# A change to a kernel

A Trainium2 kernel in raw Bass. Each change is traced through the code before it is run; then its result is given, and at the end why.

## The inputs

The reference program's inputs, by name, type and shape:

~~~text
r_dense_x: float32 [2048, 128]
ids: int32 [2048, 26]
tbl_0: float32 [1250, 128]
tbl_1: float32 [125000, 128]
tbl_2: float32 [1000, 128]
tbl_3: float32 [1000, 128]
tbl_4: float32 [12500, 128]
tbl_5: float32 [1250, 128]
tbl_6: float32 [12500, 128]
tbl_7: float32 [12500, 128]
tbl_8: float32 [1250, 128]
tbl_9: float32 [1250, 128]
tbl_10: float32 [12500, 128]
tbl_11: float32 [12500, 128]
tbl_12: float32 [1250, 128]
tbl_13: float32 [12500, 128]
tbl_14: float32 [1000, 128]
tbl_15: float32 [1000, 128]
tbl_16: float32 [12500, 128]
tbl_17: float32 [1000, 128]
tbl_18: float32 [12500, 128]
tbl_19: float32 [1250, 128]
tbl_20: float32 [1250, 128]
tbl_21: float32 [1250, 128]
tbl_22: float32 [1000, 128]
tbl_23: float32 [1000, 128]
tbl_24: float32 [1250, 128]
tbl_25: float32 [1000, 128]
W_top1: float32 [479, 512]
b_top1: float32 [512]
W_top2: float32 [512, 256]
b_top2: float32 [256]
W_top3: float32 [256, 1]
~~~

## The kernel

This version passes the check below.

~~~python
from contextlib import ExitStack
import numpy as np
import concourse.bass as bass
from concourse import mybir
F32 = mybir.dt.float32
F32R = mybir.dt.float32r
I32 = mybir.dt.int32
ALU = mybir.AluOpType
ACT = mybir.ActivationFunctionType
P = 128
D = 128
TABLES = 26
F = TABLES + 1
FPAD = 32
HID1, HID2 = 512, 256
HALF = 2 * P
KEPT = 7
CHUNKS, VROWS = 8, 125
PAIRS = [range(n, min(n + 2, KEPT)) for n in range(0, KEPT, 2)]
GATHERED = TABLES - KEPT
GROUPS = [range(f, min(f + 4, GATHERED)) for f in range(0, GATHERED, 4)]
TURNS = len(GROUPS)
Z_COLS = [(1, 8), (9, 6), (15, 6), (21, 6)]
Z_WIDTH = 8
GROUP = 4
BATCH = 8
BATCHES = P // GROUP // BATCH
RECTS = [(0, 2, 3, 5), (0, 5, 3, 8), (1, 0, 3, 11), (1, 3, 3, 14), (2, 0, 3, 18), (2, 3, 3, 20),
         (3, 0, 3, 24), (3, 3, 3, 26), (0, 0, 2, 2)]
RECT_AT = [sum(r[3] for r in RECTS[:n]) for n in range(len(RECTS))]
ZP_CHUNKS = 4
HALF_USES = [("pair", 0), ("pair", 1), ("tile 0", 0), ("tile 0", 1), ("pair", 2), ("tile 0", 2),
             ("tile 0", 3), ("pair", 3), ("tile 0", 4)] + [("tile 1", n) for n in range(TURNS)]
MLP_OUTS = HID1 // P + HID2 // P + 1
def turn_use(r, n):
    return len(HALF_USES) * (r // 2) + HALF_USES.index((f"tile {r % 2}", n))
def pair_use(a, p):
    return len(HALF_USES) * a + HALF_USES.index(("pair", p))
def share(a, tile):
    return (a, slice(0, HALF)) if tile is None else (a + tile, slice(P * tile, P * (tile + 1)))
def bass_dlrm_tower(nc, dense_t, ids_gathered, ids_kept, gathered, kept, w1, b1, w2, b2, w3, out):
    B = ids_gathered.shape[0]
    LOOPS = B // P // 4
    with ExitStack() as ctx:
        def sb(name, shape, dt=F32):
            return ctx.enter_context(nc.sbuf_tensor(name, shape, dt))
        def pb(name, shape):
            return ctx.enter_context(nc.psum_tensor(name, shape, F32))
        def sem(name):
            return ctx.enter_context(nc.semaphore(name))
        ident = sb("ident", [P, P])
        nought, turnstile = sb("nought", [P, 1]), sb("turnstile", [P, 4])
        row_int, row_no = sb("row_int", [P, CHUNKS], I32), sb("row_no", [P, CHUNKS])
        table_hi = sb("table_hi", [VROWS, KEPT, CHUNKS, D], F32R)
        table_lo = sb("table_lo", [VROWS, KEPT, CHUNKS, D], F32R)
        ids_now = sb("ids_now", [P, 4, GATHERED], I32)
        rows = sb("rows", [P, 2, GATHERED, D])
        ids_row = sb("ids_row", [P, KEPT, HALF], I32)
        hot = sb("hot", [P, 2, CHUNKS, HALF], F32R)
        stage = sb("stage", [P, KEPT + 1, HALF])
        feat = [sb(f"feat{i}", [P, P, FPAD]) for i in range(2)]
        z = [sb(f"z{i}", [P, Z_WIDTH, HALF]) for i in range(2)]
        zp = sb("zp", [P, ZP_CHUNKS, HALF])
        zp_hi = sb("zp_hi", [P, ZP_CHUNKS, HALF], F32R)
        zp_lo = sb("zp_lo", [P, ZP_CHUNKS, HALF], F32R)
        w1_hi, w1_lo = (sb(f"w1_{x}", [P, ZP_CHUNKS, HID1], F32R) for x in ("hi", "lo"))
        w2_hi, w2_lo = (sb(f"w2_{x}", [P, HID1 // P, HID2], F32R) for x in ("hi", "lo"))
        w3_sb = sb("w3_sb", [P, HID2 // P])
        b1_sb = sb("b1_sb", [P, HID1 // P])
        b2_sb = sb("b2_sb", [P, HID2 // P])
        hid1 = sb("hid1", [P, HID1 // P, HALF])
        hid1_hi = sb("hid1_hi", [P, HID1 // P, HALF], F32R)
        hid1_lo = sb("hid1_lo", [P, HID1 // P, HALF], F32R)
        hid2 = sb("hid2", [P, HID2 // P, HALF])
        y = sb("y", [1, HALF])
        ps_feat = [pb(f"ps_feat{i}", [P, 512]) for i in range(2)]
        ps_gram = [pb(f"ps_gram{i}", [P, BATCH, P]) for i in range(2)]
        ps_mlp = [pb(f"ps_mlp{i}", [P, 512]) for i in range(2)]
        constants_set = sem("constants_set")
        ident_ready = sem("ident_ready")
        row_no_ready = sem("row_no_ready")
        pads_ready = sem("pads_ready")
        weights_landed = sem("weights_landed")
        table_landed = [sem(f"table_landed{n}") for n in range(KEPT)]
        hi_ready, lo_ready = sem("hi_ready"), sem("lo_ready")
        ids_landed = [sem(f"ids_landed{r}") for r in range(4)]
        rows_landed = [[sem(f"rows_landed{r}_{n}") for n in range(TURNS)] for r in range(4)]
        passed = sem("passed")
        ids_row_landed = sem("ids_row_landed")
        ids_last_landed = sem("ids_last_landed")
        dense_landed = sem("dense_landed")
        hot_built = sem("hot_built")
        hot_used = sem("hot_used")
        turned = sem("turned")
        emptied = [sem("emptied0"), sem("emptied1")]
        staged_used = sem("staged_used")
        gram_done = sem("gram_done")
        z_copied = [sem("z_copied0"), sem("z_copied1")]
        packed = [sem("packed0"), sem("packed1")]
        packed_last = sem("packed_last")
        weights_hi = sem("weights_hi")
        weights_split = sem("weights_split")
        zp_free = sem("zp_free")
        zp_hi_ready = sem("zp_hi_ready")
        hid1_hi_ready, hid1_lo_ready = sem("hid1_hi_ready"), sem("hid1_lo_ready")
        mlp_done = sem("mlp_done")
        mlp_copied = sem("mlp_copied")
        y_written = sem("y_written")
        y_free = sem("y_free")
        block = ctx.enter_context(nc.Block())
        PACK_IN = 16 * (len(RECTS) + 1)
        def lent(n):
            if n < 4:
                return z[n // 2][0:VROWS, 4 * (n % 2):4 * (n % 2 + 1), :].rearrange("p c d -> p (c d)")
            s = CHUNKS * D // FPAD
            return feat[1][0:VROWS, s * (n - 4):s * (n - 3), :].rearrange("p s f -> p (s f)")
        w1_lent = z[1][:].rearrange("p c d -> p (c d)")
        w2_lent = zp[:].rearrange("p c d -> p (c d)")
        @block.sync
        def _(sp):
            def load_ids(at, r):
                sp.dma_start(ids_now[:, r, :], ids_gathered[bass.ds(at, P), :]).then_inc(ids_landed[r], 16)
            def load_ids_row(at):
                sp.dma_start(ids_row[:, 0:KEPT - 1, :], ids_kept[0:KEPT - 1, bass.ds(at, HALF)].partition_broadcast(P)
                             ).then_inc(ids_row_landed, 16)
            def load_ids_last(at):
                sp.dma_start(ids_row[:, KEPT - 1:KEPT, :], ids_kept[KEPT - 1:KEPT, bass.ds(at, HALF)]
                             .partition_broadcast(P)).then_inc(ids_last_landed, 16)
            def load_dense(at):
                sp.dma_start(stage[:, KEPT, :], dense_t[:, bass.ds(at, HALF)]).then_inc(dense_landed, 16)
            def pack(i, a, tile=None):
                if tile != 1:
                    sp.wait_ge(zp_free, 2 * i + a + 1)
                    sp.dma_start(zp[:, ZP_CHUNKS - 1, :], dense_t[:, bass.ds((2 * i + a) * HALF, HALF)]
                                 ).then_inc(packed[a], 16)
                for e in range(2):
                    extra = 1 if e == 1 and tile == 1 else 0
                    sp.wait_ge(z_copied[e], BATCHES // 2 * (4 * i + 2 * a + (2 if tile is None else tile + 1)) + extra)
                cols = share(a, tile)[1]
                done = packed_last if tile == 1 else packed[a]
                for (q, c, width, height), at in zip(RECTS, RECT_AT):
                    sp.dma_start(zp[at:at + height, 0:width, cols],
                                 z[a][FPAD * q:FPAD * q + height, c:c + width, cols]).then_inc(done, 16)
            def load_table(n):
                sp.dma_start(lent(n), kept[n].rearrange("(p c) d -> p (c d)", c=CHUNKS)
                             ).then_inc(table_landed[n], 16)
            load_ids(0, 0)
            load_ids_row(0)
            for n in range(KEPT):
                load_table(n)
            load_ids_last(0)
            for r in range(1, 4):
                load_ids(r * P, r)
            load_dense(0)
            sp.dma_start(w2_lent.rearrange("p (k m) -> p k m", m=HID2), w2.rearrange("(k p) m -> p k m", p=P)
                         ).then_inc(weights_landed, 16)
            sp.dma_start(w3_sb[:], w3).then_inc(weights_landed, 16)
            sp.dma_start(b1_sb[:], b1).then_inc(weights_landed, 16)
            sp.dma_start(b2_sb[:], b2).then_inc(y_free, 16)
            sp.wait_ge(lo_ready, 4)
            sp.dma_start(w1_lent, w1.rearrange("p c m -> p (c m)")).then_inc(weights_landed, 16)
            sp.wait_ge(hot_built, KEPT - 1)
            load_ids_row(HALF)
            sp.wait_ge(hot_built, KEPT)
            load_ids_last(HALF)
            with sp.Fori(0, LOOPS - 1) as i:
                for a in range(2):
                    sp.wait_ge(staged_used, 2 * (2 * i + a + 1))
                    load_dense((2 * i + a + 1) * HALF)
                    for r in range(2 * a, 2 * a + 2):
                        sp.wait_ge(turned, TURNS * (4 * i + r + 1))
                        load_ids((4 * i + r + 4) * P, r)
                    sp.wait_ge(hot_built, KEPT * (2 * i + a + 2) - 1)
                    load_ids_row((2 * i + a + 2) * HALF)
                    pack(i, a)
                    sp.wait_ge(hot_built, KEPT * (2 * i + a + 2))
                    load_ids_last((2 * i + a + 2) * HALF)
            sp.wait_ge(staged_used, 2 * (2 * LOOPS - 1))
            load_dense((2 * LOOPS - 1) * HALF)
            pack(LOOPS - 1, 0)
            pack(LOOPS - 1, 1, 0)
            pack(LOOPS - 1, 1, 1)
        @block.gpsimd
        def _(pool):
            def gather(i, r):
                pool.wait_ge(ids_landed[r], 16 * (i + 1))
                nc.gpsimd.tensor_tensor(turnstile[:, r:r + 1], nought[:], nought[:], ALU.add).then_inc(passed, 1)
                for n, group in enumerate(GROUPS):
                    for f in group:
                        nc.gpsimd.indirect_dma_start(
                            rows[:, r % 2, f, :], None, gathered[f],
                            bass.IndirectOffsetOnAxis(ap=ids_now[:, r, f:f + 1], axis=0),
                        ).then_inc(rows_landed[r][n], 16)
            nc.gpsimd.iota(row_int[:], [[1, CHUNKS]], base=0, channel_multiplier=CHUNKS).then_inc(row_no_ready, 1)
            pool.wait_ge(constants_set, 2)
            nc.gpsimd.affine_select(out=ident[:], in_=ident[:], compare_op=ALU.not_equal, fill=1.0, base=0,
                                    pattern=[[-1, P]], channel_multiplier=1).then_inc(ident_ready, 1)
            for r in range(4):
                if r >= 2:
                    pool.wait_ge(turned, TURNS * (r - 1))
                gather(0, r)
            with pool.Fori(1, LOOPS) as i:
                for r in range(4):
                    pool.wait_ge(turned, TURNS * (4 * i + r - 1))
                    pool.wait_ge(passed, 4 * i + r)
                    gather(i, r)
        def emptied_before(use, i, bank):
            return len(HALF_USES) * i + (use - bank + 1) // 2
        @block.tensor
        def _(pe):
            def bank_free(use, i):
                if use >= 2 or not isinstance(i, int) or i > 0:
                    pe.wait_ge(emptied[use % 2], emptied_before(use, i, use % 2))
            def turn(i, r, ns):
                for n in ns:
                    use = turn_use(r, n)
                    pe.wait_ge(rows_landed[r % 4][n], 16 * len(GROUPS[n]) * (i + r // 4 + 1))
                    bank_free(use, i)
                    for k, f in enumerate(GROUPS[n]):
                        mm = nc.tensor.transpose(ps_feat[use % 2][:, k * P:(k + 1) * P],
                                                 rows[:, r % 2, f, :], ident[:])
                    mm.then_inc(turned, 1)
            def look_up(i, a, p):
                use = pair_use(a, p)
                bank_free(use, i)
                for k, n in enumerate(PAIRS[p]):
                    if isinstance(i, int) and a == 0:
                        pe.wait_ge(lo_ready, n + 1)
                    pe.wait_ge(hot_built, KEPT * (2 * i + a) + n + 1)
                    for c in range(CHUNKS):
                        for table in (table_hi, table_lo):
                            mm = nc.tensor.matmul(ps_feat[use % 2][:, k * HALF:(k + 1) * HALF],
                                                  table[:, n, c, :], hot[0:VROWS, (KEPT * a + n) % 2, c, :],
                                                  start=(c == 0 and table is table_hi),
                                                  stop=(c == CHUNKS - 1 and table is table_lo))
                    mm.then_inc(hot_used, 1)
            def products(i, r, ms):
                if isinstance(i, int) and r < 2:
                    pe.wait_ge(pads_ready, r + 1)
                if ms[0] == 0:
                    for e in range(2):
                        pe.wait_ge(emptied[e], emptied_before(turn_use(r, TURNS - 1) + 1, i, e))
                    pe.wait_ge(staged_used, 4 * i + r + 1)
                x = feat[r % 2]
                for m in ms:
                    b = BATCHES * r + m
                    if b >= 2 or not isinstance(i, int) or i > 0:
                        pe.wait_ge(z_copied[b % 2], BATCHES * 2 * i + b // 2)
                    for c in range(BATCH):
                        s = GROUP * (BATCH * m + c)
                        mm = nc.tensor.matmul(
                            ps_gram[b % 2][:, c, 0:GROUP * F],
                            x[:, s:s + GROUP, :].rearrange("d s f -> d (s f)"),
                            x[:, s:s + GROUP, 0:F], start=True, stop=True)
                    mm.then_inc(gram_done, 1)
            def split_matmuls(result, w_hi, w_lo, x_hi, x_lo, n):
                terms = [(w, x) for w, x in ((w_hi, x_hi), (w_hi, x_lo), (w_lo, x_hi))]
                chunks = ZP_CHUNKS
                for c in range(chunks):
                    for k, (w, x) in enumerate(terms):
                        mm = nc.tensor.matmul(result, w[:, c, n * P:(n + 1) * P], x[:, c, :],
                                              start=(c == 0 and k == 0), stop=(c == chunks - 1 and k == 2))
                mm.then_inc(mlp_done, 1)
            def layer1(i, a, ns, turns=1):
                if ns[0] == 0:
                    pe.wait_ge(zp_free, 2 * i + a + turns + 1)
                for n in ns:
                    if n >= 1:
                        pe.wait_ge(mlp_copied, MLP_OUTS * (2 * i + a) + n - 1)
                    split_matmuls(ps_mlp[(MLP_OUTS * a + n) % 2][:, 0:HALF], w1_hi, w1_lo, zp_hi, zp_lo, n)
            def layer2(i, a, ns, parts=1):
                if ns[0] == 0:
                    pe.wait_ge(hid1_lo_ready, 2 * i + a + parts)
                for n in ns:
                    if n >= 1:
                        pe.wait_ge(mlp_copied, MLP_OUTS * (2 * i + a) + HID1 // P + n - 1)
                    split_matmuls(ps_mlp[(MLP_OUTS * a + HID1 // P + n) % 2][:, 0:HALF], w2_hi, w2_lo,
                                  hid1_hi, hid1_lo, n)
            def layer3(i, a):
                u = MLP_OUTS * a + MLP_OUTS - 1
                pe.wait_ge(mlp_copied, MLP_OUTS * 2 * i + u)
                for c in range(HID2 // P):
                    mm = nc.tensor.matmul(ps_mlp[u % 2][0:1, 0:HALF], w3_sb[:, c:c + 1], hid2[:, c, :],
                                          start=(c == 0), stop=(c == HID2 // P - 1))
                mm.then_inc(mlp_done, 1)
            def half(i, a, before):
                turn(i, 2 * a, [0, 1])
                look_up(i, a, 2)
                turn(i, 2 * a, [2, 3])
                look_up(i, a, 3)
                turn(i, 2 * a, [4])
                products(i, 2 * a, [0, 1])
                if before:
                    layer1(i, a - 1, [0, 1])
                products(i, 2 * a, [2, 3])
                turn(i, 2 * a + 1, [0, 1])
                if before:
                    layer1(i, a - 1, [2])
                turn(i, 2 * a + 1, [2, 3])
                if before:
                    layer1(i, a - 1, [3])
                turn(i, 2 * a + 1, [4])
                look_up(i, a + 1, 0)
                products(i, 2 * a + 1, [0, 1])
                if before:
                    layer2(i, a - 1, [0, 1])
                look_up(i, a + 1, 1)
                if before:
                    layer3(i, a - 1)
                products(i, 2 * a + 1, [2, 3])
            pe.wait_ge(ident_ready, 1)
            look_up(0, 0, 0)
            look_up(0, 0, 1)
            half(0, 0, False)
            pe.wait_ge(weights_split, 2)
            pe.wait_ge(weights_landed, 16 * 4)
            with pe.Fori(0, LOOPS - 1) as i:
                half(i, 1, True)
                half(i, 2, True)
            last = LOOPS - 1
            turn(last, 2, [0, 1])
            look_up(last, 1, 2)
            turn(last, 2, [2, 3])
            look_up(last, 1, 3)
            turn(last, 2, [4])
            products(last, 2, range(BATCHES))
            turn(last, 3, range(TURNS))
            products(last, 3, range(BATCHES))
            layer1(last, 0, [0, 1, 2, 3])
            layer2(last, 0, [0, 1], parts=HID1 // P)
            layer3(last, 0)
            layer1(last, 1, [0, 1, 2, 3], turns=2)
            layer2(last, 1, [0, 1], parts=2 * HID1 // P - 1)
            layer3(last, 1)
        LAST_ACT, LAST_DVE = (2, 3), (0, 1)
        def copy_products(eng, copy, ms, i, r, js=range(GROUP)):
            for m in ms:
                b = BATCHES * r + m
                eng.wait_ge(gram_done, BATCHES * 4 * i + b + 1)
                s = P * (r % 2) + GROUP * BATCH * m
                for j in js:
                    for q, (g, width) in enumerate(Z_COLS):
                        at = F * j + g
                        last = copy(
                            z[r // 2 % 2][FPAD * q:FPAD * (q + 1), 0:width, s + j:s + GROUP * BATCH:GROUP],
                            ps_gram[b % 2][FPAD * j:FPAD * (j + 1), :, at:at + width].rearrange("p b c -> p c b"))
                last.then_inc(z_copied[b % 2], 1)
        def copy_turned(eng, copy, ns, i, r):
            for n in ns:
                use = turn_use(r, n)
                eng.wait_ge(turned, TURNS * (4 * i + r) + n + 1)
                copy(feat[r % 2][:, :, GROUPS[n].start:GROUPS[n].stop].rearrange("d s f -> d f s"),
                     ps_feat[use % 2][:, 0:P * len(GROUPS[n])].rearrange("d (f s) -> d f s", s=P)).then_inc(emptied[use % 2], 1)
        @block.scalar
        def _(act):
            copy = nc.scalar.copy
            def stage_pair(i, a, p):
                use = pair_use(a, p)
                act.wait_ge(hot_used, KEPT * (2 * i + a) + PAIRS[p].stop)
                if a >= 1:
                    act.wait_ge(staged_used, 2 * (2 * i + a))
                copy(stage[:, PAIRS[p].start:PAIRS[p].stop, :],
                     ps_feat[use % 2][:, 0:HALF * len(PAIRS[p])].rearrange("d (f s) -> d f s", s=HALF)
                     ).then_inc(emptied[use % 2], 1)
            def split_zp(i, a, tile=None):
                run, cols = share(a, tile)
                if tile == 1:
                    act.wait_ge(packed_last, PACK_IN - 16)
                else:
                    act.wait_ge(packed[a % 2], PACK_IN * (i + a // 2 + 1))
                copy(zp_hi[:, :, cols], zp[:, :, cols]).then_inc(zp_hi_ready, 1)
            def split_hid1(i, a, n=None):
                ns = slice(0, HID1 // P) if n is None else slice(n, n + 1)
                act.wait_ge(mlp_copied, MLP_OUTS * (2 * i + a) + ns.stop)
                copy(hid1_hi[:, ns, :], hid1[:, ns, :]).then_inc(hid1_hi_ready, 1)
            def results(i, a, layer, ns):
                hid, bias, first = [(hid1, b1_sb, 0), (hid2, b2_sb, HID1 // P)][layer - 1]
                for n in ns:
                    act.wait_ge(mlp_done, MLP_OUTS * (2 * i + a) + first + n + 1)
                    nc.scalar.activation(hid[:, n, :], ps_mlp[(MLP_OUTS * a + first + n) % 2][:, 0:HALF],
                                         ACT.Relu, bias=bias[:, n:n + 1]).then_inc(mlp_copied, 1)
            def store_y(i, a):
                act.wait_ge(mlp_done, MLP_OUTS * (2 * i + a + 1))
                act.wait_ge(y_free, 16 * (2 * i + a + 1))
                copy(y[:], ps_mlp[(MLP_OUTS * a + MLP_OUTS - 1) % 2][0:1, 0:HALF]).then_inc(mlp_copied, 1)
                act.wait_ge(mlp_copied, MLP_OUTS * (2 * i + a + 1))
                act.dma_start(out[bass.ds((2 * i + a) * HALF, HALF), :].rearrange("b o -> o b"), y[:]
                              ).then_inc(y_free, 16)
            def half(i, a, before):
                copy_turned(act, copy, [0, 1], i, 2 * a)
                stage_pair(i, a, 2)
                copy_turned(act, copy, [3], i, 2 * a)
                stage_pair(i, a, 3)
                copy_turned(act, copy, [4], i, 2 * a)
                if before:
                    split_zp(i, a - 1)
                else:
                    act.wait_ge(lo_ready, KEPT)
                copy_products(act, copy, [0], i, 2 * a)
                if not before:
                    act.wait_ge(weights_landed, 16 * 4)
                    copy(w1_hi[:].rearrange("p c m -> p (c m)"), w1_lent).then_inc(weights_hi, 1)
                    copy(w2_hi[:].rearrange("p c m -> p (c m)"), w2_lent).then_inc(weights_hi, 1)
                if before:
                    results(i, a - 1, 1, [0, 1])
                copy_products(act, copy, [2], i, 2 * a)
                copy_turned(act, copy, [0, 1], i, 2 * a + 1)
                if before:
                    results(i, a - 1, 1, [2])
                copy_turned(act, copy, [2, 3], i, 2 * a + 1)
                if before:
                    results(i, a - 1, 1, [3])
                    split_hid1(i, a - 1)
                copy_turned(act, copy, [4], i, 2 * a + 1)
                stage_pair(i, a + 1, 0)
                copy_products(act, copy, [0], i, 2 * a + 1)
                if before:
                    results(i, a - 1, 2, [0, 1])
                stage_pair(i, a + 1, 1)
                if before:
                    store_y(i, a - 1)
                copy_products(act, copy, [2], i, 2 * a + 1)
            for n in range(KEPT):
                act.wait_ge(table_landed[n], 16)
                copy(table_hi[:, n, :, :].rearrange("p c d -> p (c d)"), lent(n)).then_inc(hi_ready, 1)
            stage_pair(0, 0, 0)
            stage_pair(0, 0, 1)
            half(0, 0, False)
            act.wait_ge(weights_split, 2)
            with act.Fori(0, LOOPS - 1) as i:
                half(i, 1, True)
                half(i, 2, True)
            last = LOOPS - 1
            copy_turned(act, copy, [0, 1], last, 2)
            stage_pair(last, 1, 2)
            copy_turned(act, copy, [3], last, 2)
            stage_pair(last, 1, 3)
            copy_turned(act, copy, [4], last, 2)
            split_zp(last, 0)
            copy_products(act, copy, [0, 2], last, 2)
            copy_turned(act, copy, [0, 2, 4], last, 3)
            copy_products(act, copy, [0, 2], last, 3)
            copy_products(act, copy, [3], last, 3, LAST_ACT)
            for n in range(HID1 // P):
                results(last, 0, 1, [n])
                split_hid1(last, 0, n)
            split_zp(last, 1, 0)
            split_zp(last, 1, 1)
            results(last, 0, 2, [0, 1])
            store_y(last, 0)
            for n in range(HID1 // P):
                results(last, 1, 1, [n])
                split_hid1(last, 1, n)
            results(last, 1, 2, [0, 1])
            store_y(last, 1)
            act.wait_ge(y_free, 16 * (2 * LOOPS + 1))
        @block.vector
        def _(dve):
            copy = nc.vector.tensor_copy
            def build(i, a, ns):
                if ns[0] == 0:
                    dve.wait_ge(ids_row_landed, 16 * (2 * i + a + 1))
                for n in ns:
                    if n == KEPT - 1:
                        dve.wait_ge(ids_last_landed, 16 * (2 * i + a + 1))
                    if a > 0 or n >= 2:
                        dve.wait_ge(hot_used, KEPT * (2 * i + a) + n - 1)
                    for c in range(CHUNKS):
                        op = nc.vector.tensor_scalar(hot[0:VROWS, (KEPT * a + n) % 2, c, :],
                                                     ids_row[0:VROWS, n, :],
                                                     row_no[0:VROWS, c:c + 1], None, ALU.is_equal)
                    op.then_inc(hot_built, 1)
            def take_staged(i, r):
                h = r // 2
                for e in range(2):
                    dve.wait_ge(emptied[e], emptied_before(pair_use(h, len(PAIRS) - 1) + 1, i, e))
                dve.wait_ge(dense_landed, 16 * (2 * i + h + 1))
                copy(feat[r % 2][:, :, GATHERED:F].rearrange("d s f -> d f s"),
                     stage[:, :, P * (r % 2):P * (r % 2) + P]).then_inc(staged_used, 1)
            def rest(lo, x, hi, cols=slice(None)):
                return nc.vector.tensor_tensor(lo[:, :, cols], x, hi[:, :, cols].bitcast(F32), ALU.subtract)
            def rest_zp(i, a, tile=None):
                run, cols = share(a, tile)
                dve.wait_ge(zp_hi_ready, 2 * i + run + 1)
                rest(zp_lo, zp[:, :, cols], zp_hi, cols).then_inc(zp_free, 1)
            def rest_hid1(i, a, n=None):
                ns = slice(0, HID1 // P) if n is None else slice(n, n + 1)
                before = (HID1 // P - 1) * a if n is not None else 0
                dve.wait_ge(hid1_hi_ready, 2 * i + a + 1 + before + ns.start)
                rest(hid1_lo[:, ns, :], hid1[:, ns, :], hid1_hi[:, ns, :]).then_inc(hid1_lo_ready, 1)
            def half(i, a, before):
                build(i, a, [6])
                copy_turned(dve, copy, [2], i, 2 * a)
                take_staged(i, 2 * a)
                if not before:
                    dve.wait_ge(lo_ready, KEPT)
                    nc.vector.memset(feat[1][:, :, F:FPAD], 0.0).then_inc(pads_ready, 1)
                take_staged(i, 2 * a + 1)
                if before:
                    rest_zp(i, a - 1)
                copy_products(dve, copy, [1], i, 2 * a)
                build(i, a + 1, [0, 1])
                copy_products(dve, copy, [3], i, 2 * a)
                if before:
                    rest_hid1(i, a - 1)
                else:
                    dve.wait_ge(weights_hi, 2)
                    rest(w1_lo, w1_lent.rearrange("p (c m) -> p c m", m=HID1), w1_hi).then_inc(weights_split, 1)
                    rest(w2_lo, w2_lent.rearrange("p (c m) -> p c m", m=HID2), w2_hi).then_inc(weights_split, 1)
                    dve.wait_ge(weights_split, 2)
                    nc.vector.memset(zp[P - 32:P, 2, :], 0.0).then_inc(zp_free, 1)
                build(i, a + 1, [2, 3])
                copy_products(dve, copy, [1], i, 2 * a + 1)
                build(i, a + 1, [4, 5])
                copy_products(dve, copy, [3], i, 2 * a + 1)
            nc.vector.memset(ident[:], 0.0).then_inc(constants_set, 1)
            nc.vector.memset(nought[:], 0.0).then_inc(constants_set, 1)
            nc.vector.memset(feat[0][:, :, F:FPAD], 0.0).then_inc(pads_ready, 1)
            dve.wait_ge(row_no_ready, 1)
            copy(row_no[:], row_int[:]).then_inc(row_no_ready, 1)
            dve.wait_ge(row_no_ready, 2)
            for n in range(KEPT):
                if n < KEPT - 1:
                    build(0, 0, [n])
                dve.wait_ge(hi_ready, n + 1)
                nc.vector.tensor_tensor(table_lo[:, n, :, :].rearrange("p c d -> p (c d)"), lent(n),
                                        table_hi[:, n, :, :].rearrange("p c d -> p (c d)").bitcast(F32),
                                        ALU.subtract).then_inc(lo_ready, 1)
            half(0, 0, False)
            with dve.Fori(0, LOOPS - 1) as i:
                half(i, 1, True)
                half(i, 2, True)
            last = LOOPS - 1
            build(last, 1, [6])
            copy_turned(dve, copy, [2], last, 2)
            take_staged(last, 2)
            take_staged(last, 3)
            rest_zp(last, 0)
            copy_products(dve, copy, [1, 3], last, 2)
            copy_turned(dve, copy, [1, 3], last, 3)
            copy_products(dve, copy, [1], last, 3)
            copy_products(dve, copy, [3], last, 3, LAST_DVE)
            for n in range(HID1 // P):
                rest_hid1(last, 0, n)
            rest_zp(last, 1, 0)
            rest_zp(last, 1, 1)
            for n in range(HID1 // P):
                rest_hid1(last, 1, n)
def lay_out_w1(w1, order):
    w = np.zeros((P, ZP_CHUNKS, w1.shape[1]), w1.dtype)
    i, j = np.triu_indices(F, k=1)
    row = np.full((F, F), -1)
    row[i, j] = row[j, i] = np.arange(len(i))
    for (q, first, width, height), at in zip(RECTS, RECT_AT):
        for c in range(width):
            g = Z_COLS[q][0] + first + c
            n = min(g, height)
            w[at:at + n, c] = w1[row[order[:n], order[g]]]
    w[:, ZP_CHUNKS - 1] = w1[len(i):]
    return w
def kernel(**inputs):
    import concourse.bacc as bacc
    from concourse.bass_utils import run_bass_kernel_spmd
    x = {k: np.asarray(v) for k, v in inputs.items()}
    tables = [x[f"tbl_{f}"] for f in range(TABLES)]
    kept = [f for f in range(TABLES) if len(tables[f]) == CHUNKS * VROWS][:KEPT]
    gathered = [f for f in range(TABLES) if f not in kept]
    order = np.array(gathered + kept + [TABLES])
    arrays = {"in_dense_t": np.ascontiguousarray(x["r_dense_x"].T)}
    arrays["in_ids_gathered"] = np.ascontiguousarray(x["ids"][:, gathered])
    arrays["in_ids_kept"] = np.ascontiguousarray(x["ids"][:, kept].T)
    for f in range(TABLES):
        arrays[f"in_tbl_{f}"] = tables[f]
    arrays["in_w1"] = lay_out_w1(x["W_top1"], order)
    arrays["in_b1"] = np.ascontiguousarray(x["b_top1"].reshape(-1, P).T)
    arrays["in_w2"] = x["W_top2"]
    arrays["in_b2"] = np.ascontiguousarray(x["b_top2"].reshape(-1, P).T)
    arrays["in_w3"] = np.ascontiguousarray(x["W_top3"].reshape(-1, P).T)
    nc = bacc.Bacc("TRN2", target_bir_lowering=False, num_devices=1)
    aps = {k: nc.dram_tensor(k, a.shape, mybir.dt.from_np(a.dtype), kind="ExternalInput").ap()
           for k, a in arrays.items()}
    out = nc.dram_tensor("out_y", (x["ids"].shape[0], 1), F32, kind="ExternalOutput").ap()
    bass_dlrm_tower(nc, aps["in_dense_t"], aps["in_ids_gathered"], aps["in_ids_kept"],
                    [aps[f"in_tbl_{f}"] for f in gathered], [aps[f"in_tbl_{f}"] for f in kept],
                    aps["in_w1"], aps["in_b1"], aps["in_w2"], aps["in_b2"], aps["in_w3"], out)
    r = run_bass_kernel_spmd(nc, [arrays], core_ids=[0])
    return r.results[0]["out_y"]
~~~

## The check

Each version is built for the chip and then run in the instruction-level simulator with its race detector on. The run must end, and the outputs must be finite and agree with the reference within bounds. A version can fail by a data race, a semaphore race, a deadlock, NaN or inf, wrong values, a read of memory that it has not written, or a refusal by the build. The simulator fills memory that was never written with NaN and refuses most reads of bytes that still belong to an earlier tile. The race detector takes semaphore waits and drains, with what follows from them, as order. Queue order serves between TensorE's matmuls and transposes, except in the row-tile case below; on another engine it does not order a compute instruction's write after an earlier compute instruction's read, whatever the distance. It also counts as data races, when nothing orders them, two engines on one PSUM bank and 32-partition quadrant, reads included; two matmuls from different row tiles of one tiling mode into one bank and quadrant; and two Pool instructions in which different Q7 cores both read or both write the same 16 partitions, the cores being counted from each operand's start partition. A wait on an engine's compute instruction covers its earlier compute instructions. Most reads of SBUF or PSUM bytes last written under another tensor's name are refused, padding included.

## Change 1, to the kernel above

~~~diff
--- before.py
+++ after.py
@@ -253,10 +253,12 @@
                             x[:, s:s + GROUP, :].rearrange("d s f -> d (s f)"),
                             x[:, s:s + GROUP, 0:F], start=True, stop=True)
                     mm.then_inc(gram_done, 1)
-            def split_matmuls(result, w_hi, w_lo, x_hi, x_lo, n):
+            def split_matmuls(result, w_hi, w_lo, x_hi, x_lo, n, part_ready=None):
                 terms = [(w, x) for w, x in ((w_hi, x_hi), (w_hi, x_lo), (w_lo, x_hi))]
                 chunks = ZP_CHUNKS
                 for c in range(chunks):
+                    if part_ready is not None:
+                        pe.wait_ge(hid1_lo_ready, part_ready + c)
                     for k, (w, x) in enumerate(terms):
                         mm = nc.tensor.matmul(result, w[:, c, n * P:(n + 1) * P], x[:, c, :],
                                               start=(c == 0 and k == 0), stop=(c == chunks - 1 and k == 2))
@@ -268,14 +270,17 @@
                     if n >= 1:
                         pe.wait_ge(mlp_copied, MLP_OUTS * (2 * i + a) + n - 1)
                     split_matmuls(ps_mlp[(MLP_OUTS * a + n) % 2][:, 0:HALF], w1_hi, w1_lo, zp_hi, zp_lo, n)
-            def layer2(i, a, ns, parts=1):
-                if ns[0] == 0:
-                    pe.wait_ge(hid1_lo_ready, 2 * i + a + parts)
+            def layer2(i, a, ns, in_parts=False):
+                part_ready = 2 * i + a + 1
+                if in_parts:
+                    part_ready += (HID1 // P - 1) * a
+                elif ns[0] == 0:
+                    pe.wait_ge(hid1_lo_ready, part_ready)
                 for n in ns:
                     if n >= 1:
                         pe.wait_ge(mlp_copied, MLP_OUTS * (2 * i + a) + HID1 // P + n - 1)
                     split_matmuls(ps_mlp[(MLP_OUTS * a + HID1 // P + n) % 2][:, 0:HALF], w2_hi, w2_lo,
-                                  hid1_hi, hid1_lo, n)
+                                  hid1_hi, hid1_lo, n, part_ready if in_parts and n == 0 else None)
             def layer3(i, a):
                 u = MLP_OUTS * a + MLP_OUTS - 1
                 pe.wait_ge(mlp_copied, MLP_OUTS * 2 * i + u)
@@ -323,14 +328,18 @@
             turn(last, 2, [2, 3])
             look_up(last, 1, 3)
             turn(last, 2, [4])
-            products(last, 2, range(BATCHES))
-            turn(last, 3, range(TURNS))
+            products(last, 2, [0, 1])
+            turn(last, 3, [0, 1])
+            products(last, 2, [2])
+            turn(last, 3, [2])
+            products(last, 2, [3])
+            turn(last, 3, [3, 4])
             products(last, 3, range(BATCHES))
             layer1(last, 0, [0, 1, 2, 3])
-            layer2(last, 0, [0, 1], parts=HID1 // P)
+            layer2(last, 0, [0, 1], in_parts=True)
             layer3(last, 0)
             layer1(last, 1, [0, 1, 2, 3], turns=2)
-            layer2(last, 1, [0, 1], parts=2 * HID1 // P - 1)
+            layer2(last, 1, [0, 1], in_parts=True)
             layer3(last, 1)
         LAST_ACT, LAST_DVE = (2, 3), (0, 1)
         def copy_products(eng, copy, ms, i, r, js=range(GROUP)):
@@ -437,8 +446,10 @@
             stage_pair(last, 1, 3)
             copy_turned(act, copy, [4], last, 2)
             split_zp(last, 0)
-            copy_products(act, copy, [0, 2], last, 2)
-            copy_turned(act, copy, [0, 2, 4], last, 3)
+            copy_products(act, copy, [0], last, 2)
+            copy_turned(act, copy, [0, 1], last, 3)
+            copy_products(act, copy, [2], last, 2)
+            copy_turned(act, copy, [2, 3, 4], last, 3)
             copy_products(act, copy, [0, 2], last, 3)
             copy_products(act, copy, [3], last, 3, LAST_ACT)
             for n in range(HID1 // P):
@@ -537,7 +548,6 @@
             take_staged(last, 3)
             rest_zp(last, 0)
             copy_products(dve, copy, [1, 3], last, 2)
-            copy_turned(dve, copy, [1, 3], last, 3)
             copy_products(dve, copy, [1], last, 3)
             copy_products(dve, copy, [3], last, 3, LAST_DVE)
             for n in range(HID1 // P):
~~~

### Trace

1. The hunks, in order.
- `split_matmuls` takes `part_ready` and waits on `hid1_lo_ready` before each chunk c.
- `layer2` replaces `parts` by `in_parts`. It touches `hid1_lo_ready`, `hid1_hi`, `hid1_lo` and the `ps_mlp` banks.
- The PE tail interleaves `products(last, 2, ..)` with `turn(last, 3, ..)`: `ps_gram`, `ps_feat`, `turned`, `gram_done`. Both closing `layer2` calls use `in_parts=True`.
- The ACT tail copies turns 0 to 4 of tile 3, interleaved with products 0 and 2 of tile 2: `feat[1]`, `emptied`, `z_copied`.
- The DVE tail loses `copy_turned(.., [1, 3], last, 3)`.

2. Does the new tail order deadlock? `HALF_USES` has 14 entries. Tile 2 has uses 16, 17, 19, 20, 22, pairs 2 and 3 have 18 and 21, and tile 3 has 23 to 27.
- PE order: m0, m1, t0, t1, m2, t2, m3, t3, t4, then tile 3's products.
- ACT order: m0, t0, t1, m2, t2, t3, t4. DVE order: m1, m3.
- t0 (use 23, bank 1) waits `emptied[1]` for 11 uses, through use 21, which ACT staged earlier. t1 (use 24) needs use 22, also copied earlier.
- m2 is b = 10 and needs `z_copied[0]` at 8·last+5, given by ACT's m0. t2 needs use 23, copied just before. m3 needs DVE's m1.
- t3 needs use 24. t4 (use 27) needs use 25, which ACT copies after m2.
- Tile 3's `products` need 14 uses of each bank. ACT empties 23 to 27, so both counts arrive. No cycle forms.

3. Is writing `feat[1]` earlier safe? ACT's first write now follows only `copy_products(act, copy, [0], last, 2)`, whose `eng.wait_ge(gram_done, BATCHES * 4 * i + b + 1)` with b = 8 asks for 16·last+9. Tile 1's products end at 16·last+8 on the same in-order PE, so the last readers of the old `feat[1]` are finished. `take_staged(last, 3)` writes columns 19 to 26, while the turns write 0 to 18; these are disjoint.

4. What went with the removed DVE block? Its waits on `turned` and its increments of `emptied[0]` for uses 24 and 26. ACT now gives those increments. DVE's later `copy_products` waits `gram_done` for b = 13, and those products themselves waited for every `emptied` increment and for `staged_used`. No DVE access depended on the removed wait. Bank 0 of `emptied` is incremented by ACT alone from use 16 on, in use order, so no count becomes ambiguous.

5. Are the part counts right? Before the last pair of halves, `hid1_lo_ready` stands at 2·last. Half 0 adds four, making 2·last+1 to 2·last+4. `part_ready` is 2·last+1, so chunk c waits for 2·last+1+c: correct. For half 1, `part_ready` is 2·last+1+1+3 = 2·last+5, and chunk 3 waits 2·last+8: correct. `chunks` is 4, equal to `HID1 // P`. Part c of `hid1_hi` precedes it through DVE's wait on `hid1_hi_ready`. Operand reads are covered.

6. Is the output bank covered for layer 2, n = 0? In half 0 this is output 4, written to `ps_mlp[(MLP_OUTS * a + HID1 // P + n) % 2]` = `ps_mlp[0]`. Output 2 of layer 1 used the same bank. It is read by ACT's `nc.scalar.activation(hid[:, n, :], ps_mlp[...])` with n = 2, which makes the third `mlp_copied` increment of this half.
- The explicit bank wait, `if n >= 1: pe.wait_ge(mlp_copied, ...)`, is skipped for n = 0.
- The preceding `layer1` n = 3 waits `mlp_copied` at base+2, which covers outputs 0 and 1 only.
- Before the change, the one `hid1_lo_ready` wait asked for 2·last+4. It followed `split_hid1` of part 3, hence all four copies, and so it freed the bank as a side effect.

7. Follow the new wait. Chunk 0 asks for 2·last+1. That count comes from DVE's `rest_hid1(last, 0, 0)`, which waits `hid1_hi_ready` for ACT's `split_hid1(last, 0, 0)`, which waits `mlp_copied` at base+1. ACT then runs `results(last, 0, 1, [1])`, its split, and only then the activation on output 2.
- Nothing reaching PE at chunk 0 covers that activation: `layer1` n = 3 gives base+2, and this part gives base+1.
- Three chunk-0 matmuls, the first with `start=True`, can therefore write `ps_mlp[0]` columns 0 to 255 while ACT reads output 2 or before it does so. The chunk-1 wait follows `split_hid1(last, 0, 1)`, which needs only base+2, so chunk 1 is equally free. Chunk 2 is the first whose wait covers the third copy.
- The Trainium skill's PSUM page states that the hardware neither arbitrates nor stalls when TensorE writes and ScalarE reads the same bank and quadrant; a semaphore must order them.

8. Does another line close it? TensorE queue order orders only PE's own writes. ACT's wait on `mlp_done` for output 2 orders its read after the layer 1 matmul, not before the layer 2 one. `results(.., 1, [3])` comes still later. In half 1 the same happens: output 11 and output 9 both fall in `ps_mlp[1]`, and chunk 0 waits only 2·last+5.

9. Do other places fail earlier? Layer 2's n = 1 (output 5) still waits `mlp_copied` at base+4, and `layer3` at base+6. No new buffer or shape arises, so there is no space or legality question. The tail's `turn` and `products` steps closed in steps 2 to 4.

10. Weighing: the missing order on `ps_mlp` between ACT's read of output 2 and PE's write of output 4 holds on every schedule as an unordered pair, and the detector goes by waits. Output 2 could also be overwritten, giving wrong values, but the race should be reported first. The forecast is a data race in a PSUM bank.

Verdict before the run: it fails with a data race (chance of passing: 4 in 100).

### Result

The version failed with a data race.

~~~text
PsumBankConflict: PSUM bank conflict (core 0): Activation READ(ps_mlp0) and the earlier PE WRITE(ps_mlp0) both use PSUM bank 6, partitions 0-31, and nothing orders them: the earlier instruction is PE instruction #2207 and engine Activation is only synchronized with PE instructions through #2192.
Prior Instruction I-2182 :  PE Matmult out=[dt.float32@ps_mlp0_set:[[512, 128], [1, 256]]] in=[dt.float32r@hid1_hi_set:[[1024, 128], [1, 256]], dt.float32r@w2_lo_set:[[1024, 128], [1, 128]]] start_tensor_calc=False stop_tensor_calc=False tile_size=(128, 128) tile_position=(0, 0) 
Current Instruction I-2921 : ACT Activation wait:S[mlp_done]>=45 out=[dt.float32@hid1_set+512:[[1024, 128], [1, 256]]] in=[dt.float32@ps_mlp0_set:[[512, 128], [1, 256]], dt.float32@b1_sb_set+2:[[4, 128], [1, 1]], 1, 0] func=ActivationFunctionType.Relu  update:S[mlp_copied]++1
~~~

## Trying a fix

Steps 6 and 7 found this fault. Activation's `mlp_done>=45` is 7·6+2+1, half 0's output 2, written to `hid1_set+512`; PE #2207 is a layer 2 matmul on `ps_mlp0`, unordered past #2192. `layer2`'s n = 0 needs `mlp_copied` at base+3, in both halves.

~~~diff
--- before.py
+++ after.py
@@ -278,5 +278,5 @@
                     pe.wait_ge(hid1_lo_ready, part_ready)
                 for n in ns:
-                    if n >= 1:
+                    if n >= 1 or in_parts:
                         pe.wait_ge(mlp_copied, MLP_OUTS * (2 * i + a) + HID1 // P + n - 1)
                     split_matmuls(ps_mlp[(MLP_OUTS * a + HID1 // P + n) % 2][:, 0:HALF], w2_hi, w2_lo,
~~~

For n = 0 the existing expression gives base+3, the copy of output 2, before chunk 0 in either half. ACT makes that copy from finished layer 1 results and needs nothing from layer 2, so no cycle arises. The part waits stay as they are. The remaining risk is a second fault in the reordered `turn` and `products` tail that this race hid; the counts there agree when recounted, so a pass is likely. Chance of passing: 91 in 100.

The patched version passed the check.

The pass confirms the `mlp_copied` wait for layer 2's n = 0 in both halves and that the reordered tail ends in the simulator; the patched version was not run on a chip. The patch cures the fault and gives up only the start of chunks 0 and 1 before output 2's copy. "needs nothing from layer 2" is false for half 1: ACT first runs `results(last, 0, 2, [0, 1])`, which waits for half 0's layer 2. PE issues that layer earlier, so no cycle arises all the same. The race also hid no deadlock in the reordered tail, which the failing run had already passed.

## Why change 1 failed

The deciding rule, in the Trainium skill's PSUM page, is that a PE write and a ScalarE read of one bank and quadrant need a semaphore. Before the change, the wait with `parts=HID1 // P` followed part 3's split, hence all four copies, and so freed the bank. The chip does not stall, so it can be harmed: a collision where the two accesses overlap, or output 2 overwritten before it is read.

The trace in hindsight. Steps 6 and 7 decided it: the skipped n = 0 wait, and chunk 0's count following only part 0's split. Both hold when recounted. Step 8's second instance, outputs 11 and 9 in `ps_mlp[1]`, follows from the same lines, but the failing run stopped before it; the patched version closes it, since its wait asks base+3 there too. The failing run already bears out step 2: the PE write and the ACT read that the message names stand behind the reordered tail in their queues, and chunk 0's wait on `hid1_lo_ready` needs an increment that stands behind DVE's tail copies.

To carry over. When one late wait is split into per-part waits, list what else the late wait guarded, here the reuse of an output PSUM bank still being read, and check that each earlier start is still ordered behind it, by a wait of its own or by one from which that order follows.
